# Transformer block: layer norm, LoRA attention, residual, gated feed-forward network

A Trainium2 kernel in raw Bass, and a series of changes to it. Each change is traced through the code, then its result is given.

The kernel runs one transformer block over four batches of 512 tokens, and splits its float32 matmul operands for the projections into `hi` and `lo` parts that three matmuls combine. Attention goes through `body` once per batch, in four slots of four heads, each slot having 16 score units. The tensor engine forms scores and weighted values, the scalar engine takes exponentials, gpsimd adds probabilities, and the vector engine reduces the next slot's maxima and divides. Meanwhile the next batch's rows are loaded into the two halves of `x_in`, normalised and transposed. Buffers sit at fixed SBUF offsets and share bytes between phases; counting semaphores order the engines and the DMAs.

## The inputs

The reference program's inputs, by name, type and shape:

~~~text
L0_attn_x: float32 [4, 512, 512]
L0_attn_Wq: float32 [512, 512]
L0_attn_bq: float32 [512]
L0_attn_Bq: float32 [16, 512]
L0_attn_Aq: float32 [512, 16]
L0_attn_Wk: float32 [512, 512]
L0_attn_bk: float32 [512]
L0_attn_Bk: float32 [16, 512]
L0_attn_Ak: float32 [512, 16]
L0_attn_Wv: float32 [512, 512]
L0_attn_bv: float32 [512]
L0_attn_Bv: float32 [16, 512]
L0_attn_Av: float32 [512, 16]
L0_attn_Wo: float32 [512, 512]
L0_attn_bo: float32 [512]
L0_attn_Bo: float32 [16, 512]
L0_attn_Ao: float32 [512, 16]
L0_ffn_w_gate: float32 [512, 2048]
L0_ffn_w_up: float32 [512, 2048]
L0_ffn_w_down: float32 [2048, 512]
~~~

## The kernel

This version passes the check below. Parts that the changes do not touch are left out, as marked.

~~~python
from contextlib import ExitStack
import concourse.bass as bass
import concourse.mybir as mybir
P = 128
F32 = mybir.dt.float32
F32R = mybir.dt.float32r
BF16 = mybir.dt.bfloat16
ALU = mybir.AluOpType
ACT = mybir.ActivationFunctionType
AX = mybir.AxisListType
BATCHES, L, D = 4, 512, 512
HEADS, HD, RANK = 16, 32, 16
FF = 2048
KT = D // P
TT = L // P
KK = L // P
GH = P // HD
GROUPS = HEADS // GH
NT = BATCHES * TT
J = 4
SB = FF // (J * P)
LORA = 8.0 / RANK
SCALE = HD ** -0.5
EPS = 1e-5
STACK = 3 * HD
UNITS = KK * GH
LAST = BATCHES - 1
PJ_LN, PJ_V, PJ_O = TT, TT, TT
AT_LN = 0
AT_Q0 = AT_LN + PJ_LN
AT_V = AT_Q0 + 2
AT_Q1 = AT_V + PJ_V
AT_Q = (AT_Q0, AT_Q1, AT_Q1 + 2)
PJ_START = AT_Q1 + 4
PJ_BODY = 2 * GROUPS + PJ_LN + PJ_V + PJ_O
STACK_DMAS = 16 * 3 * GH
M_AFTER = [0, 0] + [1] * 12 + [2, 2]
LN_AFTER = {1: 1, 11: 2, 13: 3}
STATS_AFTER, NORMALISE_AFTER = (3, 6), (9, 9)
def pj_use(what, slot=0):
    if what in ("q", "k"):
        return (0, 6, 8, 10)[slot] + (what == "k")
    return {"ln": 2, "v": 12, "o": 16}[what]
def block_kernel(nc, x, wqkvo, lora_b, lora_a, bias_cols, bo_rows, w_gu, w_down, out):
    x2_dram = nc.dram_tensor("x2_dram", [NT, P, D], F32, kind="Internal").ap()
    x2_flat = x2_dram.rearrange("t p d -> (t p d)")
    x_rows = x.rearrange("p t d -> p (t d)")
    w_gu_rows = w_gu.rearrange("p s j a n -> p (s j a n)")
    w_down_rows = w_down.rearrange("p s j d -> p (s j d)")
    start = -(-nc.sbuf_base // 64) * 64
    with ExitStack() as ctx:
        def sb(name, at_kb, shape, dt=F32):
            return nc.alloc_sbuf_tensor_at(name, [P] + shape, dt, offset=start + int(at_kb * 1024))
        def sem(name):
            return ctx.enter_context(nc.semaphore(name))
        w_hi = [sb(f"w_hi_{n}", 16 * i, [KT, D], F32R) for i, n in enumerate("qkvo")]
        w_lo = [sb(f"w_lo_{n}", 16 * i + 8, [KT, D], F32R) for i, n in enumerate("qkvo")]
        w_raw = [sb(f"w_raw_{n}", 16 * i + 8, [KT, D]) for i, n in enumerate("qkvo")]
        xnT_hi = sb("xnT_hi", 64, [KT, L], F32R)
        xnT_lo = sb("xnT_lo", 72, [KT, L], F32R)
        qk_parts = sb("qk_parts", 80, [4, L], F32R)
        Q_HI, Q_LO, K_LO, K_HI = range(4)
        qk_parts1 = sb("qk_parts1", 128, [4, L], F32R)
        x_in = sb("x_in", 88, [2, D])
        x_res = sb("x_res", 92, [2, D])
        probs = sb("probs", 96, [2, GH, L])
        oT_hi = sb("oT_hi", 96, [GROUPS, L], F32R)
        oT_lo = sb("oT_lo", 104, [GROUPS, L], F32R)
        x_first = sb("x_first", 96, [TT, D])
        p_sum = sb("p_sum", 112, [GH, L])
        v_sb = sb("v_sb", 120, [KK, D])
        o_raw = sb("o_raw", 128, [GROUPS, L])
        recip = sb("recip", 136, [L])
        bo_sb = sb("bo_sb", 138, [D])
# ... lines 75 to 86 left out
        ones = sb("ones", 206.75, [HD])
        gu_hi = sb("gu_hi", 0, [J, 2, KT * P], F32R)
        gu_lo = sb("gu_lo", 16, [J, 2, KT * P], F32R)
        gu_raw = sb("gu_raw", 16, [J, 2, KT * P])
        dn_hi = sb("dn_hi", 32, [J, D], F32R)
        dn_lo = sb("dn_lo", 40, [J, D], F32R)
        dn_raw = sb("dn_raw", 40, [J, D])
        h = sb("h", 48, [J, L])
        h_abs = sb("h_abs", 56, [J, L])
        y = sb("y", 64, [NT, D])
        hT_hi = sb("hT_hi", 96, [J, L], F32R)
        hT_lo = sb("hT_lo", 104, [J, L], F32R)
        silu = sb("silu", 112, [2, L])
        pair_max = sb("pair_max", 116, [2, L])
        pair_min = sb("pair_min", 120, [2, L])
        first_wins = sb("first_wins", 124, [2, L], BF16)
        both_01 = sb("both_01", 126, [L], BF16)
        both_23 = sb("both_23", 127, [L], BF16)
        tilt = sb("tilt", 130, [L], BF16)
# ... lines 106 to 110 left out
        banks = [ctx.enter_context(nc.psum_tensor(f"bank{i}", [P, 512], F32)) for i in range(8)]
        ps_s, ps_m, ps_pj, ps_o, ps_sum = banks[0:2], banks[2:4], banks[4:6], banks[6], banks[7]
        ps_lora = [banks[i] for i in (0, 1, 6, 7, 2, 3)]
        ps_gate, ps_up, ps_y = banks[0:2], banks[2:4], banks[4:8]
        w_loaded = [sem(f"w_loaded_{n}") for n in "qkvo"]
        x_first_loaded = sem("x_first_loaded")
        lora_loaded, bias_loaded, bo_loaded = sem("lora_loaded"), sem("bias_loaded"), sem("bo_loaded")
        consts_ready, ident_zeroed = sem("consts_ready"), sem("ident_zeroed")
        lora_ready, lora_done = sem("lora_ready"), sem("lora_done")
        lora_zeroed = [sem(f"lora_zeroed{side}") for side in range(2)]
        lora_hi, lora_lo = sem("lora_hi"), [sem(f"lora_lo{half}") for half in range(2)]
        stats_step, var_ready, rstd_ready = sem("stats_step"), sem("var_ready"), sem("rstd_ready")
        w_hi_done, w_lo_done = [[sem(f"w_{part}_done_{n}") for n in "qkvo"] for part in ("hi", "lo")]
        x_in_loaded = [sem(f"x_in_loaded{i}") for i in range(2)]
        xn_ready = sem("xn_ready")
        pj_ready, pj_done = sem("pj_ready"), sem("pj_done")
        xnT_hi_done, qk_hi_done = sem("xnT_hi_done"), sem("qk_hi_done")
        stack_loaded = [sem(f"stack_loaded{g}") for g in range(GROUPS)]
        row_loaded = sem("row_loaded")
        m_ready, m_done = sem("m_ready"), sem("m_done")
# ... lines 131 to 150 left out
        out_stored = sem("out_stored")
        def per_batch(body, eng, loop):
            body(0, True, False)
            with loop(1, LAST) as b:
                body(b, False, False)
            body(LAST, False, True)
        def per_block(step, loop):
            step(0, True, False)
            with loop(1, SB - 1) as s:
                step(s, False, False)
            step(SB - 1, False, True)
        def split_lora_lo(eng, ops, half):
            for side, copy in enumerate((2, 1)):
                eng.wait_ge(lora_hi, 2 * half + side + 1)
                if half and side:
                    eng.wait_ge(lora_lo[1], 1)
                rows, ms = slice(copy * HD, (copy + 1) * HD), slice(2 * half, 2 * half + 2)
                ops.tensor_tensor(lora_stack[rows, side, ms], lora_raw[rows, side, ms],
                                  lora_stack[rows, side, ms].bitcast(F32), ALU.subtract).then_inc(lora_lo[half], 1)
        def next_group(slot, b):
            return (slot + 1, b) if slot < GROUPS - 1 else (0, b + 1)
        def pj(b, what, slot=0, t=0):
            n = pj_use(what, slot)
            if isinstance(b, int) and b == LAST and what == "o":
                n = 2
            return PJ_START + PJ_BODY * b + n + t, (n + t) % 2
        block = ctx.enter_context(nc.Block())
        @block.sync
        def _(sp):
            sp.dma_start(x_first[:], x[:, 0:TT, :]).then_inc(x_first_loaded, 16)
            for side in range(2):
                sp.wait_ge(lora_zeroed[side], 1)
            for copy in range(3):
                for side, factor in enumerate((lora_b, lora_a)):
                    sp.dma_start(lora_raw[copy * HD:copy * HD + RANK, side], factor).then_inc(lora_loaded, 16)
            for m in range(4):
                sp.dma_start(w_raw[m][:], wqkvo[m]).then_inc(w_loaded[m], 16)
                if m == 0:
                    sp.dma_start(bias[:], bias_cols).then_inc(bias_loaded, 16)
            sp.dma_start(bo_sb[:], bo_rows).then_inc(bo_loaded, 16)
            def held(value):
                return value if isinstance(value, int) else sp.snap(value)
            def stack(g, split, parts=qk_parts):
                sp.wait_ge(pj_done, split)
                for j in range(GH):
                    for row, (of_q, of_k) in enumerate(((Q_HI, K_HI), (Q_HI, K_LO), (Q_LO, K_HI))):
                        sp.dma_start(stacks[g][row * HD:(row + 1) * HD, :, j, :].bitcast(F32),
                                     parts[j * HD:(j + 1) * HD, of_q:of_k + 1:of_k - of_q, :].bitcast(F32))\
                          .then_inc(stack_loaded[g], 16)
            def load_x_in(b, t, transposed):
                at = held(((b + 1) * TT + t) * D)
                sp.wait_ge(pj_ready, transposed)
                sp.dma_start(x_in[:, t % 2, :], x_rows[:, bass.ds(at, D)]).then_inc(x_in_loaded[t % 2], 16)
            for g in range(3):
                if g == 2:
                    for t in range(2):
                        load_x_in(0, t, AT_LN + TT)
                stack(g, AT_Q[g] + 2, qk_parts1 if g == 1 else qk_parts)
            def body(b, first, last):
                for slot in range(GROUPS):
                    if not last and slot == 0:
                        for t in range(2 if first else 0, TT):
                            load_x_in(b, t, held(pj(b, "ln", 0, t - 2)[0] + 1) if t >= 2 else
                                      held(pj(b - 1, "ln", 0, t + 2)[0] + 1))
                    if slot == 0 or not last:
                        stack((slot + 3) % GROUPS, held(pj(b, "k", slot)[0] + 1))
                    if last and slot == 1:
                        sp.wait_ge(pj_ready, pj(b, "k", 0)[0] + 1)
                        for j in range(J):
                            sp.dma_start(gu_raw[:, j], w_gu[:, 0, j]).then_inc(gu_loaded[j], 16)
                        sp.dma_start(dn_raw[:], w_down[:, 0]).then_inc(dn_loaded, 16)
                        sp.wait_ge(stack_loaded[3], STACK_DMAS * BATCHES)
                        for c in range(BATCHES - 1):
                            if c == BATCHES - 2:
                                for i in range(2):
                                    sp.wait_ge(x2_stored[i], 16 * 2 * (BATCHES - 1))
                            sp.dma_start(y[:, c * TT:(c + 1) * TT, :],
                                         x2_dram[c * TT:(c + 1) * TT].rearrange("t p d -> p t d")).then_inc(x2_back[c], 16)
                for t in range(TT):
                    if t < 2:
                        at, stored = held((b * TT + t) * D), held(32 * b)
                        if not first:
                            sp.wait_ge(x2_stored[t], stored)
                        sp.dma_start(x_res[:, t, :], x_rows[:, bass.ds(at, D)]).then_inc(x_res_loaded[t], 16)
                for t in range(TT):
                    computed, at = held(pj(b, "o", 0, t)[0] + 1), held((b * TT + t) * P * D)
                    sp.wait_ge(pj_done, computed)
                    sp.dma_start(x2_flat[bass.ds(at, P * D)].rearrange("(p d) -> p d", p=P),
                                 x_res[:, t % 2, :]).then_inc(x2_stored[t % 2], 16)
                    if t < 2:
                        at, stored = held((b * TT + t + 2) * D), held(32 * b + 16)
                        sp.wait_ge(x2_stored[t], stored)
                        sp.dma_start(x_res[:, t, :], x_rows[:, bass.ds(at, D)]).then_inc(x_res_loaded[t], 16)
            per_batch(body, sp, sp.Fori)
            for i in range(2):
                sp.wait_ge(x2_stored[i], 32 * BATCHES)
            sp.dma_start(y[:, LAST * TT:, :], x2_dram[LAST * TT:].rearrange("t p d -> p t d")).then_inc(x2_back[LAST], 16)
            def block_step(s, first, last):
                if not first:
# ... lines 250 to 258 left out
            for c in range(BATCHES):
                sp.wait_ge(y_done, NT * (SB - 1) + TT * (c + 1))
                sp.dma_start(out[:, c * TT:(c + 1) * TT, :], y[:, c * TT:(c + 1) * TT, :]).then_inc(out_stored, 16)
            sp.wait_ge(out_stored, 16 * BATCHES)
        @block.tensor
        def _(pe):
            def three(dst, a_hi, a_lo, b_hi, b_lo, first, last):
                nc.tensor.matmul(dst, a_hi, b_hi, start=first, stop=False)
                nc.tensor.matmul(dst, a_hi, b_lo, start=False, stop=False)
                return nc.tensor.matmul(dst, a_lo, b_hi, start=False, stop=last)
            def pj_free(use):
                if not isinstance(use, int) or use >= 2:
                    pe.wait_ge(pj_done, use - 1)
            def project_q(m, g, use, bank, tiles=range(KT)):
                if 0 in tiles:
                    pj_free(use)
                for c in tiles:
                    last = three(ps_pj[bank][:], w_hi[m][:, c, g * P:(g + 1) * P], w_lo[m][:, c, g * P:(g + 1) * P],
                                 xnT_hi[:, c, :], xnT_lo[:, c, :], c == 0, c == KT - 1)
                if KT - 1 in tiles:
                    last.then_inc(pj_ready, 1)
            def project_v(t, use, bank):
                pj_free(use)
                for c in range(KT):
                    last = three(ps_pj[bank][:], xnT_hi[:, c, t * P:(t + 1) * P], xnT_lo[:, c, t * P:(t + 1) * P],
                                 w_hi[2][:, c, :], w_lo[2][:, c, :], c == 0, c == KT - 1)
                last.then_inc(pj_ready, 1)
            def transpose_x(t, use, bank):
                pj_free(use)
                for c in range(KT):
                    last = nc.tensor.transpose(ps_pj[bank][:, c * P:(c + 1) * P], x_in[:, t % 2, c * P:(c + 1) * P], ident[:])
                last.then_inc(pj_ready, 1)
            def maxima_tile(g, u, n):
                j, t = u // TT, u % TT
                if not isinstance(n, int) or n >= 2:
                    pe.wait_ge(m_done, n - 1)
                nc.tensor.matmul(ps_m[u % 2][:], stacks[g][0:STACK, 0, j, t * P:(t + 1) * P], stacks[g][0:STACK, 1, j, :],
                                 start=True, stop=True).then_inc(m_ready, 1)
            def transpose_max(group):
                pe.wait_ge(m_done, UNITS * (group + 1))
                if not isinstance(group, int) or group >= 2:
                    pe.wait_ge(recip_done, group - 1)
                nc.tensor.transpose(ps_sum[0:UNITS, 0:P], neg_max_of(group), ident[:]).then_inc(maxT_ready, 1)
            def neg_max_of(group):
                return neg_max[:, GPAR[0], :]
            GPAR = [0]
            def lora(uses):
                for n in uses:
                    m, c = n // KT, n % KT
                    if n >= len(ps_lora):
                        pe.wait_ge(lora_done, n - len(ps_lora) + 1)
                    pe.wait_ge(lora_lo[m // 2], 2)
                    nc.tensor.matmul(ps_lora[n % len(ps_lora)][:], lora_stack[0:STACK, 0, m, c * P:(c + 1) * P],
                                     lora_stack[0:STACK, 1, m, :],
                                     start=True, stop=True).then_inc(lora_ready, 1)
            lora(range(0, 6))
            pe.wait_ge(consts_ready, 3)
            for t in range(TT):
                pe.wait_ge(xn_ready, t + 1)
                transpose_x(t, AT_LN + t, (AT_LN + t) % 2)
            lora(range(6, 10))
# ... lines 320 to 340 left out
            def body(b, first, last):
                for slot in range(GROUPS):
# ... lines 343 to 346 left out
                    pe.wait_ge(row_loaded, 16 * (group + 1))
                    for u in range(UNITS):
                        kt, j = u // GH, u % GH
                        n = UNITS * group + u
                        if not (first and slot == 0 and u < 2):
                            pe.wait_ge(exp_done, n - 1)
                        s = nc.tensor.matmul(ps_s[u % 2][:], stacks[slot][0:STACK + 1, 1, j, kt * P:(kt + 1) * P],
                                             stacks[slot][0:STACK + 1, 0, j, :], start=True, stop=True)
                        s.then_inc(s_ready, 1)
                        if slot == 1 and not last and u in LN_AFTER:
                            t = LN_AFTER[u]
                            pe.wait_ge(xn_ready, TT * (b + 1) + t + 1)
                            transpose_x(t, *pj(b, "ln", 0, t))
                        if maxima:
                            for _ in range(M_AFTER[u]):
                                if m_next == 0:
                                    pe.wait_ge(stack_loaded[nslot], STACK_DMAS * (nb + 1))
                                maxima_tile(nslot, m_next, UNITS * (group + 1) + m_next)
                                m_next += 1
                        if u in (5, 9, 13):
                            weigh(b, slot, group, (u - 5) // GH)
                    project = slot == 0 or not last
                    if project:
                        if slot == 1:
                            pe.wait_ge(pj_done, pj(b, "ln", 0, TT - 1)[0] + 1)
                        project_q(0, (slot + 3) % GROUPS, *pj(b, "q", slot), range(0, 1))
                    if maxima:
                        GPAR[0] = (slot + 1) % 2
                        transpose_max(group + 1)
                    weigh(b, slot, group, KK - 1)
                    if maxima:
                        pe.wait_ge(maxT_done, group + 2)
                    else:
                        pe.wait_ge(recip_done, group)
                    pe.wait_ge(psum_added, 2 * GH * (group + 1))
                    for j in range(GH):
                        nc.tensor.matmul(ps_sum[j * HD:(j + 1) * HD, :], ones[:], p_sum[:, j, :], start=True, stop=False)
                        last_mm = nc.tensor.matmul(ps_sum[j * HD:(j + 1) * HD, :], ones[:], probs[:, (KK - 1) % 2, j, :],
                                                   start=False, stop=True)
                    last_mm.then_inc(sum_ready, 1)
                    if project:
                        project_q(0, (slot + 3) % GROUPS, *pj(b, "q", slot), range(1, KT))
                        project_q(1, (slot + 3) % GROUPS, *pj(b, "k", slot))
                    if slot == 0 and not last:
                        pe.wait_ge(xn_ready, TT * (b + 1) + 1)
                        transpose_x(0, *pj(b, "ln", 0, 0))
                if not last:
                    for t in range(TT):
                        project_v(t, *pj(b, "v", 0, t))
                if first:
                    pe.wait_ge(w_lo_done[3], KT)
                pe.wait_ge(oT_lo_done, GROUPS * (b + 1))
                for t in range(TT):
                    o_use, bank = pj(b, "o", 0, t)
                    pj_free(o_use)
# ... lines 402 to 404 left out
                    last_mm.then_inc(pj_ready, 1)
            def weigh(b, slot, group, kt):
                pe.wait_ge(exp_done, UNITS * group + GH * (kt + 1))
                if kt == 0:
                    if not isinstance(group, int) or group >= 1:
                        pe.wait_ge(o_raw_done, group)
                    if slot == 0:
                        v_at = AT_V + TT - 1 if isinstance(b, int) and b == 0 else pj(b - 1, "v", 0, TT - 1)[0]
                        pe.wait_ge(pj_done, v_at + 1)
                for j in range(GH):
                    head = slot * GH + j
                    mm = nc.tensor.matmul(ps_o[j * HD:(j + 1) * HD, :], v_sb[:, kt, head * HD:(head + 1) * HD],
                                          probs[:, kt % 2, j, :], start=kt == 0, stop=kt == KK - 1)
                mm.then_inc(pv_done, 1)
            per_batch(body, pe, pe.Fori)
            def transpose_xn2(c):
                for t in range(TT):
                    if c == 0 and t == 0:
                        pe.wait_ge(pj_done, pj(LAST, "o", 0, TT - 1)[0] + 1)
                    if c >= 3:
                        pe.wait_ge(y_done, TT * (c - 3) + t + 1)
# ... lines 426 to 442 left out
            def block_step(s, first, last):
                for c in range(BATCHES):
# ... lines 445 to 461 left out
                    if first and c >= 1:
                        pe.wait_ge(xn2T_done, min(TT * (c + 2), NT))
                    if c:
                        down(q - 1, s, c - 1)
                    elif not first:
                        down(q - 1, s - 1, BATCHES - 1)
            per_block(block_step, pe.Fori)
            down(NT - 1, SB - 1, BATCHES - 1)
        @block.gpsimd
        def _(pool):
            nc.gpsimd.memset(ident[:], 0.0).then_inc(ident_zeroed, 1)
            nc.gpsimd.memset(lora_raw[0:STACK, 1], 0.0).then_inc(lora_zeroed[1], 1)
            pool.wait_ge(lora_zeroed[1], 1)
            nc.gpsimd.memset(neg_half[:], -0.5).then_inc(consts_ready, 1)
            nc.gpsimd.memset(ones[:], 1.0).then_inc(consts_ready, 1)
            pool.wait_ge(ident_zeroed, 1)
            nc.gpsimd.affine_select(out=ident[:], in_=ident[:], compare_op=ALU.not_equal, fill=1.0, base=0,
                                    pattern=[[-1, P]], channel_multiplier=1).then_inc(consts_ready, 1)
            def inverse_deviation(n, at):
                pool.wait_ge(var_ready, n + 1)
                nc.gpsimd.tensor_tensor(rstd[:, at], var_eps[:, at], neg_half[:, at], ALU.pow).then_inc(rstd_ready, 1)
            def weight_lo(m):
                for c in range(KT):
                    pool.wait_ge(w_hi_done[m], c + 1)
                    nc.gpsimd.tensor_tensor(w_lo[m][:, c], w_raw[m][:, c], w_hi[m][:, c].bitcast(F32), ALU.subtract)\
                      .then_inc(w_lo_done[m], 1)
            for g in range(GROUPS):
                pool.wait_ge(consts_ready, 3 + g)
                nc.gpsimd.memset(stacks[g][STACK:STACK + 1, 1, :, :].bitcast(F32), 1.0).then_inc(consts_ready, 1)
            pool.wait_ge(consts_ready, 3 + GROUPS)
            inverse_deviation(0, slice(0, TT))
            pool.wait_ge(rstd_ready, 1)
            split_lora_lo(pool, nc.gpsimd, 1)
            pool.wait_ge(lora_lo[1], 2)
            weight_lo(0)
            weight_lo(2)
            weight_lo(3)
            def body(b, first, last):
                for slot in range(GROUPS):
                    group = GROUPS * b + slot
                    if slot < 2 and not last:
                        inverse_deviation(2 * b + slot + 1, slice(2 * slot, 2 * slot + 2))
                    for kt in range(1, KK - 1):
                        for j in range(GH):
                            pool.wait_ge(exp_done, UNITS * group + GH * kt + j + 1)
                            if kt == 1:
                                if not isinstance(group, int) or group >= 1:
                                    pool.wait_ge(sum_ready, group)
                                a = probs[:, 0, j, :]
                            else:
                                pool.wait_ge(psum_added, 2 * GH * group + GH * (kt - 2) + j + 1)
                                a = p_sum[:, j, :]
                            nc.gpsimd.tensor_tensor(p_sum[:, j, :], a, probs[:, kt % 2, j, :], ALU.add).then_inc(psum_added, 1)
                if first:
                    pool.wait_ge(bo_loaded, 16)
                for t in range(TT):
                    pool.wait_ge(x_res_loaded[t % 2], 32 * b + 16 * (t // 2 + 1))
                    nc.gpsimd.tensor_tensor(x_res[:, t % 2, :], x_res[:, t % 2, :], bo_sb[:], ALU.add).then_inc(x_res_ready, 1)
            per_batch(body, pool, pool.Fori)
            def split_gu(s, j):
                pool.wait_ge(ffw_hi, 5 * s + j + 1)
                nc.gpsimd.tensor_tensor(gu_lo[:, j], gu_raw[:, j], gu_hi[:, j].bitcast(F32), ALU.subtract).then_inc(ffw_lo, 1)
            def split_dn(s):
                pool.wait_ge(ffw_hi, 5 * s + 5)
                nc.gpsimd.tensor_tensor(dn_lo[:], dn_raw[:], dn_hi[:].bitcast(F32), ALU.subtract).then_inc(ffw_lo, 1)
            def pow2(c):
                pool.wait_ge(var2_ready, c + 1)
                nc.gpsimd.tensor_tensor(rstd[:, 0:TT], var_eps[:, 0:TT], neg_half[:, 0:TT], ALU.pow).then_inc(rstd2_ready, 1)
            for j in range(J):
                split_gu(0, j)
# ... lines 532 to 535 left out
            def block_step(s, first, last):
                if not first:
                    split_dn(s)
                if not last:
                    for j in range(J):
                        split_gu(s + 1, j)
            per_block(block_step, pool.Fori)
        @block.scalar
        def _(act):
            def hi_of(dst, src, bias_col=None):
                if bias_col is None:
                    return nc.scalar.activation(dst, src, ACT.Copy)
                return nc.scalar.activation(dst, src, ACT.Identity, bias=bias_col)
            def xnT_part(t, use, bank):
                act.wait_ge(pj_ready, use + 1)
                hi_of(xnT_hi[:, :, t * P:(t + 1) * P],
                      ps_pj[bank][:].rearrange("p (c n) -> p c n", c=KT)).then_inc(xnT_hi_done, 1)
            def qk_part(m, g, use, bank, parts=qk_parts):
                act.wait_ge(pj_ready, use + 1)
                hi_of(parts[:, (Q_HI, K_HI)[m], :], ps_pj[bank][:], bias[:, m, g:g + 1]).then_inc(qk_hi_done, 1)
            def max_row(slot, group):
                act.wait_ge(maxT_ready, group + 1)
                if not isinstance(group, int) or group >= 1:
                    act.wait_ge(row_loaded, 16 * group)
                hi_of(row_max[0:UNITS, :], ps_sum[0:UNITS, 0:P]).then_inc(maxT_done, 1)
                act.wait_ge(maxT_done, group + 1)
                act.dma_start(stacks[slot][STACK:STACK + 1, 0, :, :].bitcast(F32), row_max[0:UNITS, :].bitcast(F32))\
                   .then_inc(row_loaded, 16)
            def weight_hi(m):
                for c in range(KT):
                    act.wait_ge(lora_done, KT * m + c + 1)
                    hi_of(w_hi[m][:, c], w_raw[m][:, c]).then_inc(w_hi_done[m], 1)
            act.wait_ge(lora_loaded, 16 * 6)
            for half in range(2):
                for side in range(2):
                    hi_of(lora_stack[0:STACK, side, 2 * half:2 * half + 2], lora_raw[0:STACK, side, 2 * half:2 * half + 2]).then_inc(lora_hi, 1)
            weight_hi(0)
            for t in range(TT):
# ... lines 574 to 586 left out
            def body(b, first, last):
                for slot in range(GROUPS):
                    group = GROUPS * b + slot
                    nslot, nb = next_group(slot, b)
                    maxima = not (last and slot == GROUPS - 1)
                    for u in range(UNITS):
                        kt, j = u // GH, u % GH
                        n = UNITS * group + u
                        act.wait_ge(s_ready, n + 1)
                        if not (first and slot == 0 and kt < 2):
                            if j == 0:
                                act.wait_ge(pv_done, KK * group + kt - 1)
                            if kt == 1:
                                if j == 0:
                                    act.wait_ge(sum_ready, group)
                            else:
                                act.wait_ge(psum_added, 2 * GH * group + (j + 1 if kt else j + 1 - GH))
                        nc.scalar.activation(probs[:, kt % 2, j, :], ps_s[u % 2][:], ACT.Exp, scale=SCALE).then_inc(exp_done, 1)
                        if slot == 1 and not last and u in LN_AFTER:
                            xnT_part(LN_AFTER[u], *pj(b, "ln", 0, LN_AFTER[u]))
                    if maxima:
                        max_row(nslot, group + 1)
                    if slot == 0 or not last:
                        prev = (slot + 2) % GROUPS
                        act.wait_ge(stack_loaded[prev], STACK_DMAS * (b + (1 if slot < 2 else 2)))
                        qk_part(0, (slot + 3) % GROUPS, *pj(b, "q", slot))
                        qk_part(1, (slot + 3) % GROUPS, *pj(b, "k", slot))
                    if slot == 0 and not last:
                        xnT_part(0, *pj(b, "ln", 0, 0))
                    if last and slot == 2:
                        ffn_weights(0)
                act.wait_ge(o_raw_done, GROUPS * (b + 1))
                for g in range(GROUPS):
                    hi_of(oT_hi[:, g, :], o_raw[:, g, :], bias[:, 2, g:g + 1]).then_inc(oT_hi_done, 1)
            def gu_hi_part(s, j):
                act.wait_ge(gu_loaded[j], 16 * (s + 1))
                hi_of(gu_hi[:, j], gu_raw[:, j]).then_inc(ffw_hi, 1)
            def dn_hi_part(s):
                act.wait_ge(dn_loaded, 16 * (s + 1))
                hi_of(dn_hi[:], dn_raw[:]).then_inc(ffw_hi, 1)
            def ffn_weights(s):
                for j in range(J):
                    gu_hi_part(s, j)
                dn_hi_part(s)
            per_batch(body, act, act.Fori)
            def xn2T_part(c):
                for t in range(TT):
                    act.wait_ge(xn2T_ready, TT * c + t + 1)
                    hi_of(xn2T_hi[:, :, c * L + t * P:c * L + (t + 1) * P],
                          ps_y[t][:].rearrange("p (c n) -> p c n", c=KT)).then_inc(xn2T_hi_done, 1)
# ... lines 637 to 640 left out
                    def gate(j):
                        n = J * q + j
                        act.wait_ge(gate_ready, n + 1)
                        if not first or n >= 2:
                            act.wait_ge(h_ready, n - 1)
                        nc.scalar.activation(silu[:, j % 2, :], ps_gate[j % 2][:], ACT.Silu).then_inc(silu_done, 1)
                    def size(j):
                        act.wait_ge(h_ready, J * q + j + 1)
                        if not first or c >= 1:
                            act.wait_ge(mask_step, 10 * (q - 1) + 3)
                        nc.scalar.activation(h_abs[:, j, :], h[:, j, :], ACT.Abs).then_inc(abs_done, 1)
# ... lines 652 to 675 left out
        def _(dve):
            def statistics(src, step, var_sem, loaded, count, tiles=range(TT), arrived=16):
                n = len(tiles)
                dve.wait_ge(loaded, arrived)
                for t in tiles:
                    nc.vector.bn_stats(stats[:, t, :], src(t)).then_inc(step, 1)
                for i, t in enumerate(tiles):
                    dve.wait_ge(step, count + i + 1)
                    nc.vector.bn_aggr(mv[:, t, :], stats[:, t, :]).then_inc(step, 1)
                dve.wait_ge(step, count + 2 * n)
                at = slice(tiles[0], tiles[0] + n)
                nc.vector.tensor_scalar(var_eps[:, at], mv[:, at, 1], EPS, None, ALU.add).then_inc(var_sem, 1)
            def normalise(dst, src, mean, r):
                return nc.vector.tensor_scalar(dst, src, mean, r, ALU.subtract, ALU.mult)
            def xnT_part(t, use, bank, n):
                dve.wait_ge(xnT_hi_done, n + 1)
                nc.vector.tensor_tensor(xnT_lo[:, :, t * P:(t + 1) * P],
                                        ps_pj[bank][:].rearrange("p (c n) -> p c n", c=KT),
                                        xnT_hi[:, :, t * P:(t + 1) * P].bitcast(F32), ALU.subtract).then_inc(pj_done, 1)
            def qk_part(m, g, bank, n, parts=qk_parts):
                dve.wait_ge(qk_hi_done, n + 1)
                nc.vector.scalar_tensor_tensor(parts[:, (Q_LO, K_LO)[m], :], ps_pj[bank][:], bias[:, m, g:g + 1],
                                               parts[:, (Q_HI, K_HI)[m], :].bitcast(F32), ALU.add, ALU.subtract).then_inc(pj_done, 1)
            def v_part(t, use, bank):
                dve.wait_ge(pj_ready, use + 1)
                nc.vector.tensor_copy(v_sb[:, t, :], ps_pj[bank][:]).then_inc(pj_done, 1)
            def reduce(u, n, par):
                dve.wait_ge(m_ready, n + 1)
                nc.vector.tensor_reduce(neg_max[:, par, u:u + 1], ps_m[u % 2][:], AX.X, ALU.max, negate=True).then_inc(m_done, 1)
            def lora_part(m):
                dve.wait_ge(w_loaded[m], 16)
                for c in range(KT):
                    n = KT * m + c
                    dve.wait_ge(lora_ready, n + 1)
                    nc.vector.scalar_tensor_tensor(w_raw[m][:, c, :], ps_lora[n % len(ps_lora)][:], LORA, w_raw[m][:, c, :],
                                                   ALU.mult, ALU.add).then_inc(lora_done, 1)
            nc.vector.memset(lora_raw[0:STACK, 0], 0.0).then_inc(lora_zeroed[0], 1)
            statistics(lambda t: x_first[:, t, :], stats_step, var_ready, x_first_loaded, 0)
            split_lora_lo(dve, nc.vector, 0)
            lora_part(0)
            dve.wait_ge(rstd_ready, 1)
            for t in range(2):
                normalise(x_in[:, t, :], x_first[:, t, :], mv[:, t, 0:1], rstd[:, t:t + 1]).then_inc(xn_ready, 1)
            for t in range(TT):
                xnT_part(t, AT_LN + t, (AT_LN + t) % 2, t)
                if t < 2:
                    normalise(x_in[:, t, :], x_first[:, t + 2, :], mv[:, t + 2, 0:1], rstd[:, t + 2:t + 3]).then_inc(xn_ready, 1)
            lora_part(1)
            for c in range(KT):
# ... lines 725 to 741 left out
            def body(b, first, last):
                for slot in range(GROUPS):
                    group = GROUPS * b + slot
                    maxima = not (last and slot == GROUPS - 1)
                    m_next = 0
                    for u in range(UNITS):
                        if slot == 1 and not last and u in LN_AFTER:
                            t = LN_AFTER[u]
                            ln_use, bank = pj(b, "ln", 0, t)
                            xnT_part(t, ln_use, bank, TT * (b + 1) + t)
                        if slot < 2 and not last and u == STATS_AFTER[slot]:
                            next_statistics(b, slot)
                        if slot < 2 and not last and u == NORMALISE_AFTER[slot]:
                            next_normalise(b, slot)
                        if maxima:
                            for _ in range(M_AFTER[u]):
                                reduce(m_next, UNITS * (group + 1) + m_next, (slot + 1) % 2)
                                m_next += 1
                    dve.wait_ge(sum_ready, group + 1)
                    nc.vector.reciprocal(recip[:], ps_sum[:]).then_inc(recip_done, 1)
                    dve.wait_ge(recip_done, group + 1)
                    if slot == 0 and not first:
                        dve.wait_ge(oT_hi_done, GROUPS * b)
                    nc.vector.tensor_tensor(o_raw[:, slot, :], ps_o[:], recip[:], ALU.mult).then_inc(o_raw_done, 1)
                    if slot == 0 or not last:
                        for m, what in enumerate("qk"):
                            qk_part(m, (slot + 3) % GROUPS, pj(b, what, slot)[1], 6 + 8 * b + 2 * slot + m)
                    if slot == 0 and not last:
                        xnT_part(0, *pj(b, "ln", 0, 0), TT * (b + 1))
                for g in range(GROUPS):
                    if not last and g < 3:
                        v_part(g, *pj(b, "v", 0, g))
                    dve.wait_ge(oT_hi_done, GROUPS * b + g + 1)
                    nc.vector.scalar_tensor_tensor(oT_lo[:, g, :], o_raw[:, g, :], bias[:, 2, g:g + 1],
                                                   oT_hi[:, g, :].bitcast(F32), ALU.add, ALU.subtract).then_inc(oT_lo_done, 1)
                if not last:
                    v_part(3, *pj(b, "v", 0, 3))
                for t in range(TT):
                    o_use, bank = pj(b, "o", 0, t)
                    dve.wait_ge(pj_ready, o_use + 1)
                    dve.wait_ge(x_res_ready, TT * b + t + 1)
                    nc.vector.tensor_tensor(x_res[:, t % 2, :], ps_pj[bank][:], x_res[:, t % 2, :], ALU.add).then_inc(pj_done, 1)
            def next_statistics(b, pair):
                dve.wait_ge(x_in_loaded[1], 32 * b + 16 * (pair + 1))
                statistics(lambda t: x_in[:, t % 2, :], stats_step, var_ready, x_in_loaded[0], 2 * TT * (b + 1) + TT * pair,
                           range(2 * pair, 2 * pair + 2), 32 * b + 16 * (pair + 1))
            def next_normalise(b, pair):
                dve.wait_ge(rstd_ready, 2 * b + pair + 2)
                for t in range(2 * pair, 2 * pair + 2):
                    normalise(x_in[:, t % 2, :], x_in[:, t % 2, :], mv[:, t, 0:1], rstd[:, t:t + 1]).then_inc(xn_ready, 1)
            per_batch(body, dve, dve.Fori)
            def norm2(c):
                statistics(lambda t: y[:, c * TT + t, :], stats2_step, var2_ready, x2_back[c], 2 * TT * c)
                dve.wait_ge(rstd2_ready, c + 1)
                for t in range(TT):
                    if c:
                        dve.wait_ge(xn2T_ready, TT * (c - 1) + t + 1)
                    normalise(xn2[:, t, :], y[:, c * TT + t, :], mv[:, t, 0:1], rstd[:, t:t + 1]).then_inc(xn2_ready, 1)
            def xn2T_part(c):
                for t in range(TT):
                    dve.wait_ge(xn2T_hi_done, TT * c + t + 1)
                    at = slice(c * L + t * P, c * L + (t + 1) * P)
                    nc.vector.tensor_tensor(xn2T_lo[:, :, at], ps_y[t][:].rearrange("p (c n) -> p c n", c=KT),
                                            xn2T_hi[:, :, at].bitcast(F32), ALU.subtract).then_inc(xn2T_done, 1)
            norm2(0)
            xn2T_part(0)
            def add_down(q, c):
                for t in range(TT):
                    dve.wait_ge(down_ready, TT * q + t + 1)
                    nc.vector.tensor_tensor(y[:, c * TT + t, :], ps_y[t][:], y[:, c * TT + t, :], ALU.add).then_inc(y_done, 1)
            def block_step(s, first, last):
                for c in range(BATCHES):
# ... lines 814 to 853 left out
def kernel(**inputs):
# ... lines 855 to 872 left out
    args = [nc.dram_tensor(k, v.shape, mybir.dt.from_np(v.dtype), kind="ExternalInput").ap() for k, v in arrays.items()]
    out = nc.dram_tensor("x_out", (P, NT, D), F32, kind="ExternalOutput").ap()
# ... lines 875 to 879 left out
~~~

## The check

Each version is built for the chip and then run in the instruction-level simulator with its race detector on. The run must end, and the outputs must be finite and agree with the reference within bounds. A version can fail by a data race (a PSUM bank conflict among them), a semaphore race, a deadlock, NaN or inf, wrong values, a read of memory that it has not written, or a refusal by the build. The simulator fills memory that was never written with NaN and refuses most reads of bytes that still belong to an earlier tile.

## Change 1, to the kernel above

~~~diff
--- before.py
+++ after.py
@@ -388,8 +388,9 @@
                         project_q(0, (slot + 3) % GROUPS, *pj(b, "q", slot), range(1, KT))
                         project_q(1, (slot + 3) % GROUPS, *pj(b, "k", slot))
                     if slot == 0 and not last:
-                        pe.wait_ge(xn_ready, TT * (b + 1) + 1)
-                        transpose_x(0, *pj(b, "ln", 0, 0))
+                        for t in range(2):
+                            pe.wait_ge(xn_ready, TT * (b + 1) + t + 1)
+                            transpose_x(t, *pj(b, "ln", 0, t))
                 if not last:
                     for t in range(TT):
                         project_v(t, *pj(b, "v", 0, t))
@@ -499,9 +500,9 @@
             def body(b, first, last):
                 for slot in range(GROUPS):
                     group = GROUPS * b + slot
-                    if slot < 2 and not last:
-                        inverse_deviation(2 * b + slot + 1, slice(2 * slot, 2 * slot + 2))
                     for kt in range(1, KK - 1):
+                        if slot < 2 and not last and kt == 2:
+                            inverse_deviation(2 * b + slot + 1, slice(2 * slot, 2 * slot + 2))
                         for j in range(GH):
                             pool.wait_ge(exp_done, UNITS * group + GH * kt + j + 1)
                             if kt == 1:
~~~

The change makes the tensor engine transpose next-batch tiles 0 and 1 at the end of slot 0, and moves `inverse_deviation` to `kt == 2`. Two things are to be checked: whether each `pj_ready` increment by `transpose_x` still matches one use that `xnT_part` consumes, and whether `inverse_deviation` raises `rstd_ready` without waiting on work held behind `next_normalise`.

`LN_AFTER` still holds `{1: 1, 11: 2, 13: 3}`. At the end of slot 0 the new loop transposes tiles 0 and 1, uses 16 and 17 in the first batch, raising `pj_ready` to 17 and then 18. In slot 1, after the score matmuls of units 0 and 1, `LN_AFTER[1]` transposes tile 1 again as use 17. `pj_free(17)` asks only for `pj_done` 16, which the first pass already had, so `x_in[:, 1, :]` is read twice.

The sync engine's load of tile 3 into that half waits for `pj(b, "ln", 0, 1)[0] + 1`, which is 18, the first pass. Nothing orders it behind the second read, so the DMA and the transposes race. The repeat also rewrites the bank that the scalar engine reads for tile 1, but that engine first has tile 0 and two exponentials to do, while the load is released at once.

`inverse_deviation` at `kt == 2` needs exponentials up to unit 7 and statistics from `u` 3, or `u` 6 in slot 1. In the body the vector engine stops for `rstd_ready` only at `u` 9, so that place holds.

Verdict: it fails with a data race.

Result: the version failed with a data race.

~~~text
RaceCondition: Single-core race (core 0)
WRITE(x_in_65) without proper synchronization with prior op READ(x_in_65) which is PE instruction #261, but this WRITE is only synchronized with PE instructions through #258. The current op is SDMA packets on HWDGE queue of SP (qSPDynamicHW) engines 0,1,2,3,4,5,6,7,8,9,10,11,12,13,14,15 (#52 on engine 0).
Prior Instruction I-953 :  PE Matmult wait:S[pj_done]>=16 out=[dt.float32@bank5_set:[[512, 128], [1, 128]]] in=[dt.float32@ident_82_set:[[128, 128], [1, 128]], dt.float32@x_in_65_set+512:[[1024, 128], [1, 128]]] start_tensor_calc=True stop_tensor_calc=True is_transpose=True tile_size=(128, 128) tile_position=(0, 0) 
[cut]
~~~

## Change 2, to the kernel above

~~~diff
--- before.py
+++ after.py
@@ -35,8 +35,8 @@
 PJ_BODY = 2 * GROUPS + PJ_LN + PJ_V + PJ_O
 STACK_DMAS = 16 * 3 * GH
 M_AFTER = [0, 0] + [1] * 12 + [2, 2]
-LN_AFTER = {1: 1, 11: 2, 13: 3}
-STATS_AFTER, NORMALISE_AFTER = (3, 6), (9, 9)
+LN_AFTER = {9: 2, 11: 3}
+STATS_AFTER, NORMALISE_AFTER = (8, 5), (14, 8)
 def pj_use(what, slot=0):
     if what in ("q", "k"):
         return (0, 6, 8, 10)[slot] + (what == "k")
@@ -62,7 +62,8 @@
         Q_HI, Q_LO, K_LO, K_HI = range(4)
         qk_parts1 = sb("qk_parts1", 128, [4, L], F32R)
         x_in = sb("x_in", 88, [2, D])
-        x_res = sb("x_res", 92, [2, D])
+        y = sb("y", 64, [NT, D])
+        x_res = y[:, LAST * TT:, :]
         probs = sb("probs", 96, [2, GH, L])
         oT_hi = sb("oT_hi", 96, [GROUPS, L], F32R)
         oT_lo = sb("oT_lo", 104, [GROUPS, L], F32R)
@@ -93,7 +94,6 @@
         dn_raw = sb("dn_raw", 40, [J, D])
         h = sb("h", 48, [J, L])
         h_abs = sb("h_abs", 56, [J, L])
-        y = sb("y", 64, [NT, D])
         hT_hi = sb("hT_hi", 96, [J, L], F32R)
         hT_lo = sb("hT_lo", 104, [J, L], F32R)
         silu = sb("silu", 112, [2, L])
@@ -202,7 +202,7 @@
                 sp.wait_ge(pj_ready, transposed)
                 sp.dma_start(x_in[:, t % 2, :], x_rows[:, bass.ds(at, D)]).then_inc(x_in_loaded[t % 2], 16)
             for g in range(3):
-                if g == 2:
+                if g == 1:
                     for t in range(2):
                         load_x_in(0, t, AT_LN + TT)
                 stack(g, AT_Q[g] + 2, qk_parts1 if g == 1 else qk_parts)
@@ -388,8 +388,9 @@
                         project_q(0, (slot + 3) % GROUPS, *pj(b, "q", slot), range(1, KT))
                         project_q(1, (slot + 3) % GROUPS, *pj(b, "k", slot))
                     if slot == 0 and not last:
-                        pe.wait_ge(xn_ready, TT * (b + 1) + 1)
-                        transpose_x(0, *pj(b, "ln", 0, 0))
+                        for t in range(2):
+                            pe.wait_ge(xn_ready, TT * (b + 1) + t + 1)
+                            transpose_x(t, *pj(b, "ln", 0, t))
                 if not last:
                     for t in range(TT):
                         project_v(t, *pj(b, "v", 0, t))
@@ -499,9 +500,9 @@
             def body(b, first, last):
                 for slot in range(GROUPS):
                     group = GROUPS * b + slot
-                    if slot < 2 and not last:
-                        inverse_deviation(2 * b + slot + 1, slice(2 * slot, 2 * slot + 2))
                     for kt in range(1, KK - 1):
+                        if slot < 2 and not last and kt == 2 - slot:
+                            inverse_deviation(2 * b + slot + 1, slice(2 * slot, 2 * slot + 2))
                         for j in range(GH):
                             pool.wait_ge(exp_done, UNITS * group + GH * kt + j + 1)
                             if kt == 1:
@@ -612,7 +613,8 @@
                         qk_part(0, (slot + 3) % GROUPS, *pj(b, "q", slot))
                         qk_part(1, (slot + 3) % GROUPS, *pj(b, "k", slot))
                     if slot == 0 and not last:
-                        xnT_part(0, *pj(b, "ln", 0, 0))
+                        for t in range(2):
+                            xnT_part(t, *pj(b, "ln", 0, t))
                     if last and slot == 2:
                         ffn_weights(0)
                 act.wait_ge(o_raw_done, GROUPS * (b + 1))
@@ -767,7 +769,8 @@
                         for m, what in enumerate("qk"):
                             qk_part(m, (slot + 3) % GROUPS, pj(b, what, slot)[1], 6 + 8 * b + 2 * slot + m)
                     if slot == 0 and not last:
-                        xnT_part(0, *pj(b, "ln", 0, 0), TT * (b + 1))
+                        for t in range(2):
+                            xnT_part(t, *pj(b, "ln", 0, t), TT * (b + 1) + t)
                 for g in range(GROUPS):
                     if not last and g < 3:
                         v_part(g, *pj(b, "v", 0, g))
~~~

The change handles next-batch tiles 0 and 1 at the end of slot 0 on three engines, shifts the statistics steps, loads `x_in` earlier and makes `x_res` a slice of `y`. Two things are to be checked: whether `x2_dram` stores finish reading `x_res` before `x_in` loads overwrite shared bytes, and whether `inverse_deviation` at `kt == 2 - slot` closes no cycle of waits through `psum_added`.

`y` starts at 64 KB with 2 KB rows, so `x_res` starts at 88 KB and its two used rows are the halves of `x_in`. Except in the last body, which loads no `x_in`, `x_res` loads follow slot 3's `stack`, whose `pj_done` wait covers body use 11, past `ln` uses 2 to 5, so the transposes have read `x_in`. Conversely, the stores of `t` 2 and 3 precede the next body's `load_x_in` on the same sync queue. Both move 128 partitions, split alike over 16 engines. The Trainium skill (DMA: Bandwidth & Descriptors) states that one ring's descriptors start in order and that an earlier one has finished reading when a later completes. The stored bytes are read first.

Exponentials of units 0 to 7 need only the previous group's adds; the rest need this group's four `kt` 1 adds. In slot 0 those adds precede `inverse_deviation`. In slot 1 they follow it, but `next_statistics` at `u` 5 needs three reductions, from score units up to 4, and tiles loaded after slot 0's transposes. `var_ready` therefore rises without this group's `psum_added`, and no cycle closes.

Verdict: it passes the check.

Result: the version passed the check.

## Change 3, to the kernel above

~~~diff
--- before.py
+++ after.py
@@ -117,8 +117,7 @@
         lora_loaded, bias_loaded, bo_loaded = sem("lora_loaded"), sem("bias_loaded"), sem("bo_loaded")
         consts_ready, ident_zeroed = sem("consts_ready"), sem("ident_zeroed")
         lora_ready, lora_done = sem("lora_ready"), sem("lora_done")
-        lora_zeroed = [sem(f"lora_zeroed{side}") for side in range(2)]
-        lora_hi, lora_lo = sem("lora_hi"), [sem(f"lora_lo{half}") for half in range(2)]
+        lora_zeroed, lora_hi, lora_lo = sem("lora_zeroed"), sem("lora_hi"), sem("lora_lo")
         stats_step, var_ready, rstd_ready = sem("stats_step"), sem("var_ready"), sem("rstd_ready")
         w_hi_done, w_lo_done = [[sem(f"w_{part}_done_{n}") for n in "qkvo"] for part in ("hi", "lo")]
         x_in_loaded = [sem(f"x_in_loaded{i}") for i in range(2)]
@@ -163,10 +162,10 @@
             for side, copy in enumerate((2, 1)):
                 eng.wait_ge(lora_hi, 2 * half + side + 1)
                 if half and side:
-                    eng.wait_ge(lora_lo[1], 1)
+                    eng.wait_ge(lora_lo, 3)
                 rows, ms = slice(copy * HD, (copy + 1) * HD), slice(2 * half, 2 * half + 2)
                 ops.tensor_tensor(lora_stack[rows, side, ms], lora_raw[rows, side, ms],
-                                  lora_stack[rows, side, ms].bitcast(F32), ALU.subtract).then_inc(lora_lo[half], 1)
+                                  lora_stack[rows, side, ms].bitcast(F32), ALU.subtract).then_inc(lora_lo, 1)
         def next_group(slot, b):
             return (slot + 1, b) if slot < GROUPS - 1 else (0, b + 1)
         def pj(b, what, slot=0, t=0):
@@ -178,8 +177,7 @@
         @block.sync
         def _(sp):
             sp.dma_start(x_first[:], x[:, 0:TT, :]).then_inc(x_first_loaded, 16)
-            for side in range(2):
-                sp.wait_ge(lora_zeroed[side], 1)
+            sp.wait_ge(lora_zeroed, 2)
             for copy in range(3):
                 for side, factor in enumerate((lora_b, lora_a)):
                     sp.dma_start(lora_raw[copy * HD:copy * HD + RANK, side], factor).then_inc(lora_loaded, 16)
@@ -307,7 +305,7 @@
                     m, c = n // KT, n % KT
                     if n >= len(ps_lora):
                         pe.wait_ge(lora_done, n - len(ps_lora) + 1)
-                    pe.wait_ge(lora_lo[m // 2], 2)
+                    pe.wait_ge(lora_lo, 2 * (m // 2 + 1))
                     nc.tensor.matmul(ps_lora[n % len(ps_lora)][:], lora_stack[0:STACK, 0, m, c * P:(c + 1) * P],
                                      lora_stack[0:STACK, 1, m, :],
                                      start=True, stop=True).then_inc(lora_ready, 1)
@@ -470,8 +468,8 @@
         @block.gpsimd
         def _(pool):
             nc.gpsimd.memset(ident[:], 0.0).then_inc(ident_zeroed, 1)
-            nc.gpsimd.memset(lora_raw[0:STACK, 1], 0.0).then_inc(lora_zeroed[1], 1)
-            pool.wait_ge(lora_zeroed[1], 1)
+            nc.gpsimd.memset(lora_raw[0:STACK, 1], 0.0).then_inc(lora_zeroed, 1)
+            pool.wait_ge(lora_zeroed, 1)
             nc.gpsimd.memset(neg_half[:], -0.5).then_inc(consts_ready, 1)
             nc.gpsimd.memset(ones[:], 1.0).then_inc(consts_ready, 1)
             pool.wait_ge(ident_zeroed, 1)
@@ -492,7 +490,7 @@
             inverse_deviation(0, slice(0, TT))
             pool.wait_ge(rstd_ready, 1)
             split_lora_lo(pool, nc.gpsimd, 1)
-            pool.wait_ge(lora_lo[1], 2)
+            pool.wait_ge(lora_lo, 4)
             weight_lo(0)
             weight_lo(2)
             weight_lo(3)
@@ -709,7 +707,7 @@
                     dve.wait_ge(lora_ready, n + 1)
                     nc.vector.scalar_tensor_tensor(w_raw[m][:, c, :], ps_lora[n % len(ps_lora)][:], LORA, w_raw[m][:, c, :],
                                                    ALU.mult, ALU.add).then_inc(lora_done, 1)
-            nc.vector.memset(lora_raw[0:STACK, 0], 0.0).then_inc(lora_zeroed[0], 1)
+            nc.vector.memset(lora_raw[0:STACK, 0], 0.0).then_inc(lora_zeroed, 1)
             statistics(lambda t: x_first[:, t, :], stats_step, var_ready, x_first_loaded, 0)
             split_lora_lo(dve, nc.vector, 0)
             lora_part(0)
~~~

The change merges the two `lora_zeroed` semaphores into one and the two `lora_lo` semaphores into one, with wait values renumbered to running totals. Two things are to be checked: whether `lora_zeroed` at 1 tells gpsimd all that its wait must establish, and whether `lora_lo` at 2 in `lora` can only mean that both half-0 subtractions on the vector engine have finished.

Two memsets now raise `lora_zeroed`: gpsimd's on `lora_raw[0:STACK, 1]` and the vector engine's on `lora_raw[0:STACK, 0]`. No printed line orders one against the other. Gpsimd then runs `pool.wait_ge(lora_zeroed, 1)`, which must show that its own memset has finished. Either increment brings the count to 1, so the wait can pass on the vector engine's alone. That is a semaphore race. The sync engine's `wait_ge(lora_zeroed, 2)` still needs both before a factor lands in `lora_raw`, so here a chip's values would stand; the checker's rule is what breaks.

`lora_lo` receives two increments from the vector engine for half 0 and two from gpsimd for half 1. `lora` for `m` 0 and 1 waits for 2. Gpsimd's first subtraction waits for `rstd_ready` and `lora_hi` 3, not for the vector engine's second, so one from each also makes 2, and a matmul could read a half 0 whose second side is unsplit. That fault could harm a chip, but it comes later: `lora_hi` follows the factor loads, which stand behind the sync engine's `lora_zeroed` wait.

Verdict: it fails with a semaphore race.

Result: the version failed with a semaphore race.

~~~text
SemaphoreRace: Pool (I-4875) waits for semaphore $112 lora_zeroed >= 1, which can be met by Pool (I-4873) (incremented it to 1) and also by DVE (I-6980) (incremented it to 2): on hardware the wait may pass after either.
~~~

## Change 4, on top of change 2

~~~diff
--- before.py
+++ after.py
@@ -62,8 +62,7 @@
         Q_HI, Q_LO, K_LO, K_HI = range(4)
         qk_parts1 = sb("qk_parts1", 128, [4, L], F32R)
         x_in = sb("x_in", 88, [2, D])
-        y = sb("y", 64, [NT, D])
-        x_res = y[:, LAST * TT:, :]
+        x_res = sb("x_res", 92, [2, D])
         probs = sb("probs", 96, [2, GH, L])
         oT_hi = sb("oT_hi", 96, [GROUPS, L], F32R)
         oT_lo = sb("oT_lo", 104, [GROUPS, L], F32R)
@@ -94,6 +93,7 @@
         dn_raw = sb("dn_raw", 40, [J, D])
         h = sb("h", 48, [J, L])
         h_abs = sb("h_abs", 56, [J, L])
+        y = sb("y", 64, [NT, D])
         hT_hi = sb("hT_hi", 96, [J, L], F32R)
         hT_lo = sb("hT_lo", 104, [J, L], F32R)
         silu = sb("silu", 112, [2, L])
@@ -353,6 +353,8 @@
                         s = nc.tensor.matmul(ps_s[u % 2][:], stacks[slot][0:STACK + 1, 1, j, kt * P:(kt + 1) * P],
                                              stacks[slot][0:STACK + 1, 0, j, :], start=True, stop=True)
                         s.then_inc(s_ready, 1)
+                        if u in (6, 10, 14):
+                            weigh(b, slot, group, (u - 6) // GH)
                         if slot == 1 and not last and u in LN_AFTER:
                             t = LN_AFTER[u]
                             pe.wait_ge(xn_ready, TT * (b + 1) + t + 1)
@@ -363,8 +365,6 @@
                                     pe.wait_ge(stack_loaded[nslot], STACK_DMAS * (nb + 1))
                                 maxima_tile(nslot, m_next, UNITS * (group + 1) + m_next)
                                 m_next += 1
-                        if u in (5, 9, 13):
-                            weigh(b, slot, group, (u - 5) // GH)
                     project = slot == 0 or not last
                     if project:
                         if slot == 1:
~~~

The change gives `x_res` its own allocation at 92 KB again and issues the first three `weigh` calls after the score matmuls of units 6, 10 and 14, ahead of transposes and maxima. Two things are to be checked: whether each `weigh` raises `pv_done` before the tensor engine waits on an exponential needing it, and whether `x_res` is drained before `y` is loaded over it.

In group g the tensor engine issues the scores of unit `u` after `exp_done` reaches 16g + u - 1. At `u` 6, 10 and 14 it has therefore seen 16g + 5, 16g + 9 and 16g + 13, while `weigh` asks for 16g + 4, 16g + 8 and 16g + 12, so those waits already hold. The scalar engine needs `pv_done` 4g + 1 before unit 8 and 4g + 2 before unit 12. The tensor engine first needs unit 8's exponential at `u` 10 and unit 12's at `u` 14, one `weigh` later each time. The third `weigh` gives 4g + 3 for the next group's unit 0, and the fourth, after the loop, gives 4g + 4 for its unit 4. Each increment precedes its need.

`x_res` at 92 KB covers rows 14 and 15 of `y`. The three early loads of `y` fill rows 0 to 11, ending at 88 KB. Rows 12 to 15 are loaded only after `sp.wait_ge(x2_stored[i], 32 * BATCHES)` for both halves. Each body stores each half twice, 32 counts, so 128 means that every store has landed and `x_res` is drained.

Verdict: it passes the check.

Result: the version passed the check.
